# A change to a kernel

A Trainium2 kernel in raw Bass. Each change is traced through the code before it is run; then its result is given, and at the end why.

## The inputs

From the reference program:

~~~python
kernel_name = 'mk_conv_seq_d4_conv_nhwc768_r2_ee526c'
~~~

The reference program's inputs, by name, type and shape:

~~~text
x: float32 [2, 64, 64, 384]
L0_conv_w1: float32 [2, 8, 48, 48]
L0_conv_b1: float32 [2, 8, 48]
L0_conv_w2: float32 [2, 8, 48, 48]
L0_conv_b2: float32 [2, 8, 48]
L1_conv_ln1_g: float32 [384]
L1_conv_ln1_b: float32 [384]
L1_conv_ln2_g: float32 [384]
L1_conv_ln2_b: float32 [384]
L1_conv_w1: float32 [2, 8, 48, 48]
L1_conv_b1: float32 [2, 8, 48]
L1_conv_w2: float32 [2, 8, 48, 48]
L1_conv_b2: float32 [2, 8, 48]
L1_conv_mlp_w1: float32 [384, 1536]
L1_conv_mlp_b1: float32 [1536]
L1_conv_mlp_w2: float32 [1536, 384]
L1_conv_mlp_b2: float32 [384]
L2_conv_w1r: float32 [48, 48]
L2_conv_w1i: float32 [48, 48]
L2_conv_b1: float32 [48, 2]
L2_conv_w2r: float32 [48, 48]
L2_conv_w2i: float32 [48, 48]
L2_conv_b2: float32 [48, 2]
L3_conv_w1: float32 [8, 48, 48, 2]
L3_conv_b1: float32 [8, 48, 2]
L3_conv_w2: float32 [8, 48, 48, 2]
L3_conv_b2: float32 [8, 48, 2]
~~~

## The kernel

This version passes the check below. Parts that the changes do not touch are left out, as marked.

~~~python
from contextlib import ExitStack
import concourse.bass as bass
from concourse import mybir
ALU = mybir.AluOpType
ACT = mybir.ActivationFunctionType
F32 = mybir.dt.float32
F32R = mybir.dt.float32r
P = 128
BATCH, SIDE, CHANNELS = 2, 64, 384
BLOCKS, BLOCK = 8, 48
PAIR = 2 * BLOCK
PAIRS = CHANNELS // PAIR
HALF = SIDE // 2
HIDDEN = 4 * CHANNELS
KC, HC = CHANNELS // P, HIDDEN // P
TOKENS = 4 * P
TILES = BATCH * SIDE * SIDE // TOKENS
LAG = 2
WPART = 2 * CHANNELS
WPARTS = KC * HIDDEN // WPART
LAMBDA = 0.01
ONE_ROW = SIDE + BLOCK
ONE_GELU = 8.0
LN_EPS = 1e-5
LAYERS = 4
SPAN = BATCH * HALF
CHAN = 8
CHUNKS = BLOCK // CHAN
ROWCHUNK = 8
ROWCHUNKS = SIDE // ROWCHUNK
PARTS = 4
PART_ROWS = SIDE // PARTS
COLS = 8
RING = CHUNKS
AHEAD = 3
STATS = PAIRS + 1
SIGNS = 5
C_D1, C_D2, C_D2A, C_D2B, C_SIGN = [P * n for n in range(5)]
C_ID, C_D5, C_D5H, C_D6, C_COLS = [C_SIGN + SIGNS + P * n for n in range(5)]
ROWS = ONE_ROW + 1
MIX = SIDE + BLOCK
SECOND, BIAS = ROWS, ROWS + PAIR
W_COLS = BIAS + 1
MINUS = W_COLS
W_ALL = W_COLS + BLOCK
W_STEPS = 6
class Layer:
    def __init__(self, index, kh, forward, inverse, act, shrink, norm):
        self.index, self.kh, self.forward, self.inverse = index, kh, forward, inverse
        self.act, self.shrink, self.norm = act, shrink, norm
        self.full = kh == SIDE
        sizes = [6, 8, 8, 8, 8, 8, 8, 6, 6] if self.full else [8] * 8
        starts = [sum(sizes[:n]) for n in range(len(sizes))]
        self.groups = list(zip(starts, sizes))
        self.n = len(sizes)
        self.f1_at = [0, 1, 3, 5, 7, 8] if self.full else [0, 1, 3, 4, 6, 7]
        self.f5_at = [2, 3, 4, 5, 6, 7] if self.full else [1, 2, 3, 4, 5, 6]
    def column(self, slot):
        if slot >= SPAN:
            return slot - SPAN, C_D2B
        return slot, C_D2A if slot < BATCH else C_D2
LAYER = [Layer(0, SIDE, 1.0, 1.0 / SIDE, ACT.Relu, True, False),
# ... lines 63 to 65 left out
SEGMENTS = [(0, BLOCKS), (BLOCKS, 2 * BLOCKS), (2 * BLOCKS, 4 * BLOCKS)]
UNITS = LAYERS * PAIRS
def layer_of(g):
    return LAYER[g // BLOCKS]
def groups_before(g):
    return sum(LAYER[n // BLOCKS].n for n in range(g))
def shrunk_before(g):
    return sum(LAYER[n // BLOCKS].n for n in range(g) if LAYER[n // BLOCKS].shrink)
def buffer_of(unit):
    return unit % 3 if unit < 2 * PAIRS else (unit - 2 * PAIRS) % 3
def uses_before(unit):
    return sum(buffer_of(n) == buffer_of(unit) for n in range(unit))
def rows_at(g, t):
    if t == layer_of(g).n - 1:
        return g - 1, 0
    return g - 2, t + 1 if t < ROWCHUNKS - 1 else None
def iterate(engine, count, body):
    body(0, False)
    with engine.Fori(1, count - 1) as i:
        body(i, False)
    body(count - 1, True)
def first_of(i):
    return isinstance(i, int) and i == 0
def wait_past(engine, semaphore, value):
    if not isinstance(value, int) or value > 0:
        engine.wait_ge(semaphore, value)
def build(nc, x, consts, spectral, lncols, ln1, cols, w1, w2, b2, out):
    with ExitStack() as ctx:
        def sb(name, shape):
            return ctx.enter_context(nc.sbuf_tensor(name, shape, F32))
        def sbr(name, shape):
            return ctx.enter_context(nc.sbuf_tensor(name, shape, F32R))
        def sem(name):
            return ctx.enter_context(nc.semaphore(name))
        after = [nc.dram_tensor(f"after_{n}", (BATCH, SIDE * SIDE, CHANNELS), F32).ap() for n in range(4)]
        layer_in = [x, after[0], after[2], after[3]]
# ... lines 102 to 116 left out
        xs = [sb("xs0", [P, SIDE, PAIR])]
        with ExitStack() as scope:
            def sb(name, shape, dtype=F32):
                return scope.enter_context(nc.sbuf_tensor(name, shape, dtype))
            xs.extend([sb("xs1", [P, SIDE, PAIR]), sb("xs2", [P, SIDE, PAIR])])
            with nc.sbuf_tensor("wraw", [P, WPART], F32) as wraw:
# ... lines 123 to 133 left out
        with ExitStack() as scope:
            def sb(name, shape, dtype=F32):
                return scope.enter_context(nc.sbuf_tensor(name, shape, dtype))
            om = sb("om", [P, 2, 4, CHANNELS])
            mth = sb("mth", [P, 2, KC, TOKENS], F32R)
            with nc.sbuf_tensor("w1raw", [P, KC * HIDDEN], F32) as w1raw:
                pass
            w1l = sb("w1l", [P, KC * HIDDEN], F32R)
            b2row = sb("b2row", [P, CHANNELS])
            g = sb("g", [P, 2, TOKENS])
            sb("rest", [P, SIDE * PAIR - KC * HIDDEN - CHANNELS - 2 * TOKENS])
            xm = sb("xm", [P, 2, 4, CHANNELS])
            mt = sb("mt", [P, KC, TOKENS])
            sb("rest2", [P, SIDE * STATS * 6 + RING * CHAN * SIDE - 2 * 4 * CHANNELS - KC * TOKENS])
            with nc.sbuf_tensor("w2raw", [P, KC * HIDDEN], F32) as w2raw:
                pass
            w2l = sb("w2l", [P, KC * HIDDEN], F32R)
            w2h = sb("w2h", [P, KC * HIDDEN], F32R)
            gl = sb("gl", [P, 4, TOKENS], F32R)
            xh = sb("xh", [P, 2, 4, CHANNELS])
            mtl = sb("mtl", [P, 2, KC, TOKENS], F32R)
            gh = sb("gh", [P, 4, TOKENS], F32R)
        ps = ctx.enter_context(nc.psum_tensor("ps", [P, 8, 512], F32))
        F1_BANKS, F6_BANKS = (0, 1), (6, 7)
        F2_BANK, M1_BANK, M2_BANK, F5_BANK = 2, 3, 4, 5
        LAST_BANKS = (F5_BANK, M1_BANK)
        TURN_BANKS, MM1_BANKS, MM2_BANKS = (6, 7), (4, 5), (0, 1, 2, 3)
        s_first, s_second, s_const, s_wts = sem("s_first"), sem("s_second"), sem("s_const"), sem("s_wts")
        x_loaded = [sem(f"x_loaded{n}") for n in range(3)]
        stored = [sem(f"stored{n}") for n in range(3)]
# ... lines 164 to 169 left out
        res_ready, gap_clear, u_clear = sem("res_ready"), sem("gap_clear"), sem("u_clear")
# ... lines 171 to 176 left out
        w2_loaded, w2_high, w2_low = sem("w2_loaded"), sem("w2_high"), sem("w2_low")
        m_loaded = [sem("m_loaded0"), sem("m_loaded1")]
        m_stored = [sem("m_stored0"), sem("m_stored1")]
        st2_done, mv2_ready, rs2_step, rstd2_ready = sem("st2_done"), sem("mv2_ready"), sem("rs2_step"), sem("rstd2_ready")
        xh_ready, skip_ready = sem("xh_ready"), sem("skip_ready")
        turned, mt_ready, mt_high, mt_low = sem("turned"), sem("mt_ready"), sem("mt_high"), sem("mt_low")
        mm1_done, g_ready, g_high, g_low = sem("mm1_done"), sem("g_ready"), sem("g_high"), sem("g_low")
        mm2_done, om_ready = sem("mm2_done"), sem("om_ready")
        def basis(col, width=P):
            return const[:, col:col + width]
        ident = basis(C_ID)
        LOADS = 16 * BATCH * PARTS
        TURN_AT = 8
        def image(a, b, first, rows, unit):
            i = unit % PAIRS
            return a[b].rearrange("(h w) c -> w h c", w=SIDE)[:, first:first + rows, i * PAIR:(i + 1) * PAIR]
        def residual(g, first, rows):
            n = g % 2
            return xs[buffer_of(g // 2)][:, first:first + rows, n * BLOCK:(n + 1) * BLOCK]
        def channels(g, k):
            first = g % 2 * BLOCK + k * CHAN
            return xs[buffer_of(g // 2)][:, :, first:first + CHAN].rearrange("p h c -> p c h")
        def tile_view(a, n):
            return a.rearrange("b (n j p) c -> p (b n) j c", p=P, j=4)[:, bass.ds(n, 1)].rearrange("p o j c -> p (o j) c")
        block = ctx.enter_context(nc.Block())
        @block.sync
        def _(sp):
            def load_weights(unit):
                layer, i = unit // PAIRS, unit % PAIRS
                if unit >= 2:
                    sp.wait_ge(w_ready, W_STEPS * (unit - 1))
                sp.dma_start(wstage[:, unit % 2, :, :],
                             spectral[layer].rearrange("(g k) p n -> p g k n", k=2)[:, i]
                             ).then_inc(w_loaded[unit % 2], 16)
            def load_rows(unit, b, part):
                sp.dma_start(xs[buffer_of(unit)][b * SIDE:(b + 1) * SIDE, part * PART_ROWS:(part + 1) * PART_ROWS, :],
                             image(layer_in[unit // PAIRS], b, part * PART_ROWS, PART_ROWS, unit)
                             ).then_inc(x_loaded[buffer_of(unit)], 16)
            def load_unit(unit):
                for part in range(PARTS):
                    for b in range(BATCH):
                        load_rows(unit, b, part)
            def store_unit(unit):
                for part in range(PARTS):
                    sp.wait_ge(res_ready, ROWCHUNKS * (2 * unit + 1) + PART_ROWS // ROWCHUNK * (part + 1))
                    for b in range(BATCH):
                        sp.dma_start(image(layer_out[unit // PAIRS], b, part * PART_ROWS, PART_ROWS, unit),
                                     xs[buffer_of(unit)][b * SIDE:(b + 1) * SIDE,
                                                         part * PART_ROWS:(part + 1) * PART_ROWS, :]
                                     ).then_inc(stored[buffer_of(unit)], 16)
            def wait_stored(unit):
                sp.wait_ge(stored[buffer_of(unit)], LOADS * (uses_before(unit) + 1))
            def split_loads():
                for m in range(WPARTS):
                    if m:
                        sp.wait_ge(wpart_high, m)
                    sp.dma_start(wraw[:, :], w1[m // 2 * P:(m // 2 + 1) * P, m % 2 * WPART:(m % 2 + 1) * WPART]
                                 ).then_inc(wpart_loaded, 16)
            def units(first, last):
                for unit in range(first, last):
                    if unit + 2 < UNITS:
                        load_weights(unit + 2)
                    if unit == 2 * PAIRS - 1:
                        sp.wait_ge(f2_done, groups_before(2 * BLOCKS))
                        sp.dma_start(w2raw[:, :].rearrange("p (k n) -> p k n", k=HC),
                                     w2.rearrange("(k p) n -> p k n", p=P)).then_inc(w2_loaded, 16)
                    store_unit(unit)
                    if unit == 2 * PAIRS - 3:
                        wait_stored(unit)
                        sp.dma_start(w1raw[:, :].rearrange("p (k n) -> p k n", k=KC),
                                     w1.rearrange("(k p) n -> p k n", p=P)).then_inc(w1_loaded, 16)
                    elif unit + 3 < last:
                        wait_stored(unit)
                        if unit < PAIRS:
                            sp.wait_ge(st_done, SIDE * (unit + 1 if unit < PAIRS - 1 else STATS))
                        load_unit(unit + 3)
            def token_mlp_moves():
                wait_stored(2 * PAIRS - 2)
                wait_stored(2 * PAIRS - 1)
                for r in range(2):
                    sp.dma_start(xm[:, r], tile_view(after[1], r)).then_inc(m_loaded[r], 16)
                sp.dma_start(b2row[:, :], b2.partition_broadcast(P)).then_inc(s_wts, 16)
                def body(i, last):
                    for r in range(2):
                        if last and r == 1:
                            for n in range(2):
                                sp.wait_ge(m_stored[n], 16 * (TILES // 2 - 1))
                            for b in range(BATCH):
                                for part in range(PARTS if b == 0 else PARTS - 1):
                                    load_rows(2 * PAIRS, b, part)
                        sp.wait_ge(om_ready, 4 * (r + 1) + i * 8)
                        sp.dma_start(tile_view(after[2], 2 * i + r), om[:, r]).then_inc(m_stored[r], 16)
                        if not last:
                            sp.dma_start(xm[:, r], tile_view(after[1], 2 * i + (2 + r))).then_inc(m_loaded[r], 16)
                iterate(sp, TILES // 2, body)
                for r in range(2):
                    sp.wait_ge(m_stored[r], 16 * TILES // 2)
                load_rows(2 * PAIRS, 1, PARTS - 1)
            sp.dma_start(const[:, 0:C_D2], consts[:, 0:C_D2]).then_inc(s_first, 16)
            for n in range(2):
                sp.dma_start(xs[0][n * SIDE:(n + 1) * SIDE, :, 0:BLOCK], image(x, n, 0, SIDE, 0)[:, :, 0:BLOCK]
                             ).then_inc(x_first, 16)
            sp.dma_start(const[:, C_D2:C_ID], consts[:, C_D2:C_ID]).then_inc(s_second, 16)
            load_weights(0)
            for n in range(2):
                sp.dma_start(xs[0][n * SIDE:(n + 1) * SIDE, :, BLOCK:PAIR], image(x, n, 0, SIDE, 0)[:, :, BLOCK:PAIR]
                             ).then_inc(x_loaded[0], 16 * PARTS)
            sp.dma_start(const[:, C_ID:], consts[:, C_ID:]).then_inc(s_const, 16)
            load_unit(1)
            load_weights(1)
            load_unit(2)
            sp.dma_start(lnrow[:, :, :], ln1.rearrange("a c -> (a c)").partition_broadcast(P)
                         .rearrange("p (a c) -> p a c", a=2)).then_inc(s_wts, 16)
            sp.dma_start(lncol[:, :, :], lncols).then_inc(s_wts, 16)
            sp.dma_start(colp[:, :], cols).then_inc(s_wts, 16)
            split_loads()
            units(0, 2 * PAIRS)
# ... lines 294 to 300 left out
        def _(pe):
            def f1(g, k):
                L = layer_of(g)
# ... lines 304 to 306 left out
                elif L.norm:
                    pe.wait_ge(xn_ready, n - CHUNKS * (BLOCKS + 1) + 1)
                else:
                    pe.wait_ge(xt_ready, n + 1 - (CHUNKS * BLOCKS if L.index > 1 else 0))
                if n >= 2:
                    pe.wait_ge(z_ready, n - 1)
                for c in range(CHAN):
                    for a in range(2):
                        mm = pe.matmul(ps[a * SIDE:(a + 1) * SIDE, F1_BANKS[n % 2], c * SPAN:(c + 1) * SPAN],
                                       xn[:, n % RING, c, :], basis(C_D1 + a * SPAN, SPAN), start=True, stop=True)
                mm.then_inc(f1_done, 1)
            def f2(g, t):
                L = layer_of(g)
# ... lines 320 to 331 left out
            def m1(g, t):
                L = layer_of(g)
                unit = g // 2
                if t == 0 and g % 2 == 0:
                    pe.wait_ge(w_ready, W_STEPS * (unit + 1))
                n = groups_before(g) + t
                pe.wait_ge(zf_ready, n + 1)
                width = L.groups[t][1] * L.kh
                for rows in (slice(0, SIDE), slice(SIDE, ROWS)):
                    mm = pe.matmul(ps[rows, M1_BANK, 0:width], w[unit % 2][0:MIX, g % 2, rows],
                                   zf[0:MIX, n % 2, 0:width], start=True, stop=True)
                mm.then_inc(m1_done, 1)
            def m2(g, t):
                L = layer_of(g)
# ... lines 346 to 358 left out
            def f5(g, k, bank=F5_BANK, reuse=1):
                L = layer_of(g)
# ... lines 361 to 376 left out
            def f6(g, k):
                n = ROWCHUNKS * g + k
                if k == 0:
                    pe.wait_ge(v_ready, CHUNKS * (g + 1))
                if n >= 2:
                    pe.wait_ge(res_ready, n - 1)
                rows = slice(k * ROWCHUNK, (k + 1) * ROWCHUNK)
                for a in range(2):
                    mm = pe.matmul(ps[a * SIDE:(a + 1) * SIDE, F6_BANKS[n % 2], 0:ROWCHUNK * BLOCK],
                                   basis(C_D6 + a * SIDE, SIDE), v[:, g % 2, rows, :].rearrange("p h c -> p (h c)"),
                                   start=True, stop=True)
                mm.then_inc(f6_done, 1)
            def spectral(first, last):
                for k in range(CHUNKS):
                    f1(first, k)
                for g in range(first, last):
                    L = layer_of(g)
                    for t in range(L.n):
                        if t:
                            m1(g, t - 1)
                        elif g > first:
                            m1(g - 1, layer_of(g - 1).n - 1)
                        done, k = rows_at(g, t)
                        if done >= first and k is not None:
                            f6(done, k)
                        f2(g, t)
                        if t in L.f1_at and g + 1 < last:
                            f1(g + 1, L.f1_at.index(t))
                        if t in L.f5_at and g > first:
                            f5(g - 1, L.f5_at.index(t))
                        if t:
                            m2(g, t - 1)
                        elif g > first:
                            m2(g - 1, layer_of(g - 1).n - 1)
                g = last - 1
                m1(g, layer_of(g).n - 1)
                for k in range(1, 4):
                    f6(g - 1, k)
                m2(g, layer_of(g).n - 1)
                f6(g - 1, 4)
                for k in range(CHUNKS):
                    if k < 3:
                        f6(g - 1, 5 + k)
                    f5(g, k, LAST_BANKS[k % 2], 2)
                for k in range(ROWCHUNKS):
                    f6(g, k)
            def turn(r, i, k):
                if k == 0:
                    pe.wait_ge(xh_ready, 4 * (r + 1) + i * 8)
                if k >= 2:
                    pe.wait_ge(mt_ready, KC * r + k - 1 + i * (2 * KC))
                for j in range(4):
                    mm = pe.transpose(ps[:, TURN_BANKS[k % 2], j * P:(j + 1) * P],
                                      xh[:, r, j, k * P:(k + 1) * P], ident)
                mm.then_inc(turned, 1)
            def token_mlp():
                def first(r, i, n):
                    if n == 0:
                        pe.wait_ge(mt_low, KC * (r + 1) + i * (2 * KC))
                    if n >= 2:
                        pe.wait_ge(g_ready, HC * r + n - 1 + i * (2 * HC))
                    if r == 0 and first_of(i):
                        pe.wait_ge(w1_low, n + 1)
                    for k in range(KC):
                        at = slice(k * HIDDEN + n * P, k * HIDDEN + (n + 1) * P)
                        for m, (a, b) in enumerate([(w1h, mth), (w1h, mtl), (w1l, mth)]):
                            mm = pe.matmul(ps[:, MM1_BANKS[n % 2], :], a[:, at], b[:, r, k, :],
                                           start=k == 0 and m == 0, stop=k == KC - 1 and m == 2)
                    mm.then_inc(mm1_done, 1)
                def second(r, i, n):
                    pe.wait_ge(g_low, HC * r + n + 1 + i * (2 * HC))
                    if r == 0 and first_of(i):
                        pe.wait_ge(w2_low, n + 1)
                    if n == 0:
                        wait_past(pe, om_ready, 4 * r + i * 8)
                    at = slice(n * CHANNELS, (n + 1) * CHANNELS)
                    for j in range(4):
                        part = slice(j * P, (j + 1) * P)
                        for m, (a, b) in enumerate([(gh, w2h), (gh, w2l), (gl, w2h)]):
                            mm = pe.matmul(ps[:, MM2_BANKS[j], 0:CHANNELS], a[:, n % 4, part], b[:, at],
                                           start=n == 0 and m == 0, stop=n == HC - 1 and m == 2)
                        if n == HC - 1:
                            mm.then_inc(mm2_done, 1)
                def tile(r, i, following):
                    for t in range(HC + LAG):
                        if t < HC:
                            first(r, i, t)
                        if 0 <= t - TURN_AT < KC and following:
                            turn(*following, t - TURN_AT)
                        if t >= LAG:
                            second(r, i, t - LAG)
                def body(i, last):
                    tile(0, i, (1, i))
                    tile(1, i, None if last else (0, i + 1))
                for k in range(KC):
                    turn(0, 0, k)
                iterate(pe, TILES // 2, body)
# ... lines 474 to 480 left out
        def _(act):
            def f1(g, k):
                n = CHUNKS * g + k
                act.wait_ge(f1_done, n + 1)
                act.activation(z[:, g % 2, :, k * CHAN:(k + 1) * CHAN],
                               ps[:, F1_BANKS[n % 2], :].rearrange("p (c s) -> p s c", s=SPAN),
                               ACT.Copy, scale=layer_of(g).forward).then_inc(z_ready, 1)
            def normalise_row(r):
                if r == 0:
                    act.wait_ge(f1_done, CHUNKS * BLOCKS)
                    act.wait_ge(x_loaded[buffer_of(PAIRS)], LOADS * (uses_before(PAIRS) + 1))
                if r % ROWCHUNK == 0:
                    act.wait_ge(rstd_ready, r // ROWCHUNK + 1)
                act.activation(xn[:, :, :, r], xs[buffer_of(PAIRS)][:, r, 0:BLOCK].rearrange("p (k c) -> p k c", c=CHAN),
                               ACT.Identity, scale=rstd[:, r:r + 1], bias=shift[:, r:r + 1]).then_inc(rows_ready, 1)
            def f2(g, t):
                L = layer_of(g)
# ... lines 498 to 518 left out
            def m1(g, t):
                L = layer_of(g)
                n = groups_before(g) + t
                act.wait_ge(m1_done, n + 1)
                width = L.groups[t][1] * L.kh
                act.activation(h[0:ROWS, n % 2, 0:width], ps[0:ROWS, M1_BANK, 0:width],
                               L.act, bias=w[g // 2 % 2][0:ROWS, g % 2, BIAS:W_COLS]).then_inc(h_ready, 1)
            def f5(g, k, bank=F5_BANK):
                act.wait_ge(f5_done, CHUNKS * g + k + 1)
                if k == 0 and g >= 2:
                    act.wait_ge(f6_done, ROWCHUNKS * (g - 1))
                act.activation(v[:, g % 2, :, k * CHAN:(k + 1) * CHAN],
                               ps[:, bank, :].rearrange("p (c h) -> p h c", h=SIDE), ACT.Copy,
                               scale=layer_of(g).inverse).then_inc(v_ready, 1)
            def split(m):
                act.wait_ge(wpart_loaded, 16 * (m + 1))
                act.activation(w1h[:, m * WPART:(m + 1) * WPART], wraw[:, :], ACT.Copy).then_inc(wpart_high, 1)
            def spectral(first, last):
                if LAYER[first // BLOCKS].norm:
                    for r in range(SIDE):
                        normalise_row(r)
                for k in range(CHUNKS):
                    f1(first, k)
                for g in range(first, last):
                    L = layer_of(g)
                    for t in range(L.n):
                        if t:
                            m1(g, t - 1)
                        elif g > first:
                            m1(g - 1, layer_of(g - 1).n - 1)
                        f2(g, t)
                        if t in L.f1_at and g + 1 < last:
                            f1(g + 1, L.f1_at.index(t))
                        if t in L.f5_at and g > first:
                            f5(g - 1, L.f5_at.index(t))
                        if g == 1 and 1 <= t <= WPARTS:
                            split(t - 1)
                g = last - 1
                m1(g, layer_of(g).n - 1)
                for k in range(CHUNKS):
                    f5(g, k, LAST_BANKS[k % 2])
            def turn(r, i, k):
                if r == 0 and k == 0 and first_of(i):
                    act.wait_ge(s_wts, 48)
                act.wait_ge(turned, KC * r + k + 1 + i * (2 * KC))
                act.activation(mt[:, k, :], ps[:, TURN_BANKS[k % 2], :], ACT.Identity,
                               scale=colp[:, HC + k:HC + k + 1],
                               bias=colp[:, HC + KC + k:HC + KC + k + 1]).then_inc(mt_ready, 1)
            def token_mlp():
                def first(r, i, n):
                    act.wait_ge(mm1_done, HC * r + n + 1 + i * (2 * HC))
                    wait_past(act, g_low, HC * r + n - 1 + i * (2 * HC))
                    act.activation(g[:, n % 2, :], ps[:, MM1_BANKS[n % 2], :], ACT.Gelu,
                                   bias=colp[:, n:n + 1]).then_inc(g_ready, 1)
                    act.wait_ge(g_ready, HC * r + n + 1 + i * (2 * HC))
                    act.activation(gh[:, n % 4, :], g[:, n % 2, :], ACT.Copy).then_inc(g_high, 1)
                def tile(r, i, following):
                    for t in range(HC):
                        first(r, i, t)
                        if 0 <= t - TURN_AT < KC and following:
                            turn(*following, t - TURN_AT)
                def body(i, last):
                    tile(0, i, (1, i))
                    tile(1, i, None if last else (0, i + 1))
                act.wait_ge(w2_loaded, 16)
                for n in range(HC):
                    at = slice(n * CHANNELS, (n + 1) * CHANNELS)
                    act.activation(w2h[:, at], w2raw[:, at], ACT.Copy).then_inc(w2_high, 1)
                for k in range(KC):
                    turn(0, 0, k)
                iterate(act, TILES // 2, body)
            spectral(*SEGMENTS[0])
            spectral(*SEGMENTS[1])
            token_mlp()
            spectral(*SEGMENTS[2])
        @block.vector
        def _(dve):
            def m2(g, t):
                L = layer_of(g)
# ... lines 598 to 602 left out
                if L.shrink:
                    part = clamp[0:2 * L.kh, 0:size * BLOCK]
                    dve.tensor_scalar(part, data, LAMBDA, -LAMBDA, ALU.min, ALU.max).then_inc(clamped, 1)
                    dve.wait_ge(clamped, shrunk_before(g) + t + 1)
                    dve.tensor_tensor(to, turned, part.rearrange("p (s c) -> p c s", c=BLOCK),
# ... lines 608 to 610 left out
                else:
                    block = g - BLOCKS
                    if block == 0:
                        dve.wait_ge(s_wts, 48)
                    dve.tensor_copy(to, turned).then_inc(u_part, 1)
                    dve.wait_ge(u_part, block + 1)
# ... lines 617 to 619 left out
            def f6(g, k):
                n = ROWCHUNKS * g + k
                L = layer_of(g)
                if L.norm and k == 0:
                    dve.wait_ge(sum_ready, CHUNKS * (g - BLOCKS + 1))
                dve.wait_ge(f6_done, n + 1)
                to = residual(g, k * ROWCHUNK, ROWCHUNK)
                dve.tensor_tensor(to, ps[:, F6_BANKS[n % 2], 0:ROWCHUNK * BLOCK].rearrange("p (h c) -> p h c", c=BLOCK),
                                  to, ALU.add).then_inc(res_ready, 1)
                last = g >= BLOCKS - 2
                if L.index == 0 and (g % 2 or last):
                    dve.wait_ge(res_ready, n + 1)
                    if g == 1 and k == 0:
                        dve.wait_ge(wpart_high, WPARTS)
                    for r in range(k * ROWCHUNK, (k + 1) * ROWCHUNK):
                        data = xs[buffer_of(g // 2)][:, r, :]
                        if last:
                            data = data[:, g % 2 * BLOCK:(g % 2 + 1) * BLOCK]
                        dve.bn_stats(st[:, r, g - PAIRS + 1 if last else g // 2, :], data).then_inc(st_done, 1)
                    if g == BLOCKS - 1:
                        dve.wait_ge(st_done, (STATS - 1) * SIDE + (k + 1) * ROWCHUNK)
                        for r in range(k * ROWCHUNK, (k + 1) * ROWCHUNK):
                            dve.bn_aggr(mv[:, r, :], st[:, r].rearrange("p a b -> p (a b)")).then_inc(mv_ready, 1)
# ... lines 643 to 658 left out
            def split_first(n):
                if n == 0:
                    dve.wait_ge(w1_loaded, 16)
                    dve.wait_ge(wpart_high, WPARTS)
                low, raw, high = (a[:, :].rearrange("p (k n) -> p k n", k=KC)[:, :, n * P:(n + 1) * P]
                                  for a in (w1l, w1raw, w1h))
                dve.tensor_tensor(low, raw, high, ALU.subtract).then_inc(w1_low, 1)
            def spectral(first, last):
                norm = LAYER[first // BLOCKS].norm
                if norm:
                    for n in range(CHUNKS, CHUNKS + AHEAD):
                        centre(n)
                for g in range(first, last):
                    L = layer_of(g)
                    for t in range(L.n):
                        done, k = rows_at(g, t)
                        if done >= first and k is not None:
                            f6(done, k)
                        if t:
                            m2(g, t - 1)
                        elif g > first:
                            m2(g - 1, layer_of(g - 1).n - 1)
                        if norm and t in L.f1_at:
                            n = CHUNKS * (g + 1 - first) + L.f1_at.index(t) + AHEAD
                            if n < CHUNKS * (last - first):
                                centre(n)
                        if norm and 0 <= L.n * (g - last + 2) + t - 4 < HC:
                            split_first(L.n * (g - last + 2) + t - 4)
                g = last - 1
                for k in range(1, 4):
                    f6(g - 1, k)
                m2(g, layer_of(g).n - 1)
                for k in range(4, ROWCHUNKS):
                    f6(g - 1, k)
                for k in range(ROWCHUNKS):
                    f6(g, k)
            def statistics(r, i):
                dve.wait_ge(m_loaded[r], 16 + i * 16)
                for j in range(4):
                    dve.bn_stats(stat[:, j, :], xm[:, r, j, :]).then_inc(st2_done, 1)
                dve.wait_ge(st2_done, 4 * (r + 1) + i * 8)
                dve.tensor_copy(counts[:, :], stat[:, :, 0])
                for j in range(4):
                    dve.bn_aggr(mv2[:, r, j, :], stat[:, j, :]).then_inc(mv2_ready, 1)
            def normalise(r, i):
                dve.wait_ge(mv2_ready, 4 * (r + 1) + i * 8)
                dve.wait_ge(rstd2_ready, r + 1 + i * 2)
                for j in range(4):
                    dve.tensor_scalar(xh[:, r, j, :], xm[:, r, j, :], mv2[:, r, j, 0:1], rstd2[:, r, j:j + 1],
                                      ALU.subtract, ALU.mult).then_inc(xh_ready, 1)
            def split_input(r, i, k):
                dve.wait_ge(mt_ready, KC * r + k + 1 + i * (2 * KC))
                dve.tensor_copy(mth[:, r, k, :], mt[:, k, :]).then_inc(mt_high, 1)
                dve.wait_ge(mt_high, KC * r + k + 1 + i * (2 * KC))
                dve.tensor_tensor(mtl[:, r, k, :], mt[:, k, :], mth[:, r, k, :],
                                  ALU.subtract).then_inc(mt_low, 1)
            def split_second(n):
                dve.wait_ge(w2_high, n + 1)
                at = slice(n * CHANNELS, (n + 1) * CHANNELS)
                dve.tensor_tensor(w2l[:, at], w2raw[:, at], w2h[:, at], ALU.subtract).then_inc(w2_low, 1)
            def token_mlp():
                def split_hidden(r, i, n):
                    dve.wait_ge(g_high, HC * r + n + 1 + i * (2 * HC))
                    dve.tensor_tensor(gl[:, n % 4, :], g[:, n % 2, :], gh[:, n % 4, :],
                                      ALU.subtract).then_inc(g_low, 1)
                def results(r, i):
                    dve.wait_ge(skip_ready, r + 1 + i * 2)
                    wait_past(dve, m_stored[r], i * 16)
                    for j in range(4):
                        dve.wait_ge(mm2_done, 4 * r + j + 1 + i * 8)
                        dve.tensor_tensor(om[:, r, j, :], ps[:, MM2_BANKS[j], 0:CHANNELS], xm[:, r, j, :],
                                          ALU.add).then_inc(om_ready, 1)
                def tile(r, i, following):
                    for t in range(HC):
                        if r == 0 and first_of(i):
                            split_second(t)
                        split_hidden(r, i, t)
                        if following:
                            if t == TURN_AT - 5:
                                statistics(*following)
                            if t == TURN_AT - 3:
                                normalise(*following)
                            if 0 <= t - TURN_AT < KC:
                                split_input(*following, t - TURN_AT)
                    results(r, i)
                def body(i, last):
                    tile(0, i, (1, i))
                    tile(1, i, None if last else (0, i + 1))
                statistics(0, 0)
                normalise(0, 0)
                for k in range(KC):
                    split_input(0, 0, k)
                iterate(dve, TILES // 2, body)
            dve.memset(ps[HALF:SIDE, F2_BANK, :], 0.0).then_inc(gap_clear, 1)
            spectral(*SEGMENTS[0])
            spectral(*SEGMENTS[1])
            token_mlp()
            dve.wait_ge(om_ready, 4 * TILES)
            dve.memset(ps[HALF:SIDE, F2_BANK, :], 0.0).then_inc(gap_clear, 1)
            spectral(*SEGMENTS[2])
        @block.gpsimd
        def _(pool):
            pool.memset(power[:, :], -0.5).then_inc(rs_step, 1)
            pool.memset(eps[:, :], LN_EPS).then_inc(rs_step, 1)
            def weights(unit):
# ... lines 764 to 777 left out
                if gelu:
                    pool.tensor_scalar(row[:, :, imag:BIAS], one[:, :, imag:BIAS],
                                       const[0:ROWS, C_SIGN + 3:C_SIGN + 4], None, ALU.mult).then_inc(w_ready, 1)
                else:
                    pool.tensor_copy(row[:, :, imag:BIAS], one[:, :, imag:BIAS]).then_inc(w_ready, 1)
                pool.tensor_copy(row[:, :, BIAS:W_COLS], one[:, :, BIAS:W_COLS]).then_inc(w_ready, 1)
                pool.tensor_scalar(row[:, :, MINUS:W_ALL], one[:, :, imag:BIAS], const[0:ROWS, C_SIGN + 4:C_SIGN + 5],
                                   None, ALU.mult).then_inc(w_ready, 1)
            def turn(g, k):
                unit = g // 2
                if k == 0:
                    if g == 0:
                        pool.wait_ge(x_first, 16 * BATCH)
                    elif g % 2 == 0 or unit == 0:
                        pool.wait_ge(x_loaded[buffer_of(unit)], LOADS * (uses_before(unit) + 1))
                n = CHUNKS * g + k
                if n >= RING:
                    pool.wait_ge(f1_done, n - RING + 1)
                pool.tensor_copy(xn[:, n % RING], channels(g, k)).then_inc(xt_ready, 1)
            def keep(n):
                g, k = BLOCKS + n // CHUNKS, n % CHUNKS
                data, channel = channels(g, k), n * CHAN
                pool.wait_ge(f1_done, CHUNKS * BLOCKS + n + 1)
                scale = lnrow[:, 0, channel:channel + CHAN].unsqueeze(2).to_broadcast([P, CHAN, SIDE])
                pool.tensor_tensor(xn[:, n % RING], xn[:, n % RING], scale, ALU.mult).then_inc(gained, 1)
                pool.wait_ge(gained, n + 1)
                pool.tensor_tensor(data, data, xn[:, n % RING], ALU.add).then_inc(sum_ready, 1)
            def root(k):
                at = slice(k * ROWCHUNK, (k + 1) * ROWCHUNK)
                pool.wait_ge(mv_ready, (k + 1) * ROWCHUNK)
                pool.tensor_tensor(rstd[:, at], mv[:, at, 1], eps[:, :].to_broadcast([P, ROWCHUNK]), ALU.add).then_inc(rs_step, 1)
                pool.tensor_scalar(shift[:, at], mv[:, at, 0], -1.0, None, ALU.mult).then_inc(rs_step, 1)
                pool.wait_ge(rs_step, 4 + 3 * k)
                pool.tensor_tensor(rstd[:, at], rstd[:, at], power[:, :].to_broadcast([P, ROWCHUNK]), ALU.pow).then_inc(rs_step, 1)
                pool.wait_ge(rs_step, 5 + 3 * k)
                pool.tensor_tensor(shift[:, at], shift[:, at], rstd[:, at], ALU.mult).then_inc(rstd_ready, 1)
            def token_mlp():
                def root2(r, i):
                    pool.wait_ge(mv2_ready, 4 * (r + 1) + i * 8)
                    pool.tensor_tensor(rstd2[:, r, :], mv2[:, r, :, 1], eps[:, :].to_broadcast([P, 4]), ALU.add).then_inc(rs2_step, 1)
                    pool.wait_ge(rs2_step, r + 1 + i * 2)
                    pool.tensor_tensor(rstd2[:, r, :], rstd2[:, r, :], power[:, :].to_broadcast([P, 4]), ALU.pow).then_inc(rstd2_ready, 1)
                    pool.wait_ge(s_wts, 64)
                    pool.wait_ge(xh_ready, 4 * (r + 1) + i * 8)
                    pool.tensor_tensor(xm[:, r], xm[:, r], b2row[:, :].unsqueeze(1).to_broadcast([P, 4, CHANNELS]),
                                       ALU.add).then_inc(skip_ready, 1)
                with pool.Fori(0, TILES // 2) as i:
                    root2(0, i)
                    root2(1, i)
            def spectral(first, last):
                for g in range(first, last):
                    for k in range(CHUNKS):
                        if layer_of(g).norm:
                            keep(CHUNKS * (g - first) + k)
                        else:
                            turn(g, k)
                        if k == 2 and g % 2 and g > first + 1 and g + 1 < 4 * BLOCKS:
                            weights((g + 1) // 2)
                    if g == 0:
                        pool.wait_ge(s_second, 16)
                        weights(0)
                    if g == 1:
                        weights(1)
# ... lines 841 to 878 left out
def pack_spectral(w1, b1, w2, b2, one):
    import numpy as np
    t = np.zeros((BLOCKS, P, W_COLS), np.float32)
    for row in range(2):
        rows = slice(row * SIDE, row * SIDE + BLOCK)
        for to in range(2):
            t[:, rows, to * SIDE:to * SIDE + BLOCK] = w1[row ^ to]
            t[:, rows, SECOND + to * BLOCK:SECOND + (to + 1) * BLOCK] = w2[row ^ to]
        t[:, ONE_ROW, SECOND + row * BLOCK:SECOND + (row + 1) * BLOCK] = b2[row]
        t[:, rows, BIAS] = b1[row]
    t[:, ONE_ROW, BIAS] = one
    return t
def ln_columns(g, b):
    import numpy as np
    t = np.zeros((P, 2, BLOCKS), np.float32)
    for row in range(2):
        t[row * SIDE:row * SIDE + BLOCK, 0] = g.reshape(BLOCKS, BLOCK).T
    t[0:BLOCK, 1] = b.reshape(BLOCKS, BLOCK).T
    return t
def kernel(**inputs):
# ... lines 899 to 902 left out
    def all_blocks(t):
        return np.broadcast_to(t, (BLOCKS,) + t.shape)
# ... lines 905 to 927 left out
    args = [nc.dram_tensor(k, t.shape, mybir.dt.from_np(t.dtype), kind="ExternalInput").ap() for k, t in arrays.items()]
    out = nc.dram_tensor("out", (BATCH, SIDE * SIDE, CHANNELS), F32, kind="ExternalOutput").ap()
# ... lines 930 to 933 left out
~~~

## The check

Each version is built for the chip and then run in the instruction-level simulator with its race detector on. The run must end, and the outputs must be finite and agree with the reference within bounds. A version can fail by a data race, a semaphore race, a deadlock, NaN or inf, wrong values, a read of memory that it has not written, or a refusal by the build. The simulator fills memory that was never written with NaN and refuses most reads of bytes that still belong to an earlier tile. The race detector takes semaphore waits and drains, with what follows from them, as order. Queue order serves between TensorE's matmuls and transposes, except in the row-tile case below; on another engine it does not order a compute instruction's write after an earlier compute instruction's read, whatever the distance. It also counts as data races, when nothing orders them, two engines on one PSUM bank and 32-partition quadrant, reads included; two matmuls from different row tiles of one tiling mode into one bank and quadrant; and two Pool instructions in which different Q7 cores both read or both write the same 16 partitions, the cores being counted from each operand's start partition. A wait on an engine's compute instruction covers its earlier compute instructions. Most reads of SBUF or PSUM bytes last written under another tensor's name are refused, padding included.

## Change 1, to the kernel above

~~~diff
--- before.py
+++ after.py
@@ -135,7 +135,8 @@
             def sb(name, shape, dtype=F32):
                 return scope.enter_context(nc.sbuf_tensor(name, shape, dtype))
             om = sb("om", [P, 2, 4, CHANNELS])
-            mth = sb("mth", [P, 2, KC, TOKENS], F32R)
+            mth = [None, sb("mth1", [P, KC, TOKENS], F32R)]
+            mtl = [None, sb("mtl1", [P, KC, TOKENS], F32R)]
             with nc.sbuf_tensor("w1raw", [P, KC * HIDDEN], F32) as w1raw:
                 pass
             w1l = sb("w1l", [P, KC * HIDDEN], F32R)
@@ -151,7 +152,8 @@
             w2h = sb("w2h", [P, KC * HIDDEN], F32R)
             gl = sb("gl", [P, 4, TOKENS], F32R)
             xh = sb("xh", [P, 2, 4, CHANNELS])
-            mtl = sb("mtl", [P, 2, KC, TOKENS], F32R)
+            mth[0] = sb("mth0", [P, KC, TOKENS], F32R)
+            mtl[0] = sb("mtl0", [P, KC, TOKENS], F32R)
             gh = sb("gh", [P, 4, TOKENS], F32R)
         ps = ctx.enter_context(nc.psum_tensor("ps", [P, 8, 512], F32))
         F1_BANKS, F6_BANKS = (0, 1), (6, 7)
@@ -179,6 +181,7 @@
         m_stored = [sem("m_stored0"), sem("m_stored1")]
         st2_done, mv2_ready, rs2_step, rstd2_ready = sem("st2_done"), sem("mv2_ready"), sem("rs2_step"), sem("rstd2_ready")
         xh_ready, skip_ready = sem("xh_ready"), sem("skip_ready")
+        head_copied, tail_copied = sem("head_copied"), sem("tail_copied")
         turned, mt_ready, mt_high, mt_low = sem("turned"), sem("mt_ready"), sem("mt_high"), sem("mt_low")
         mm1_done, g_ready, g_high, g_low = sem("mm1_done"), sem("g_ready"), sem("g_high"), sem("g_low")
         mm2_done, om_ready = sem("mm2_done"), sem("om_ready")
@@ -196,8 +199,8 @@
         def channels(g, k):
             first = g % 2 * BLOCK + k * CHAN
             return xs[buffer_of(g // 2)][:, :, first:first + CHAN].rearrange("p h c -> p c h")
-        def tile_view(a, n):
-            return a.rearrange("b (n j p) c -> p (b n) j c", p=P, j=4)[:, bass.ds(n, 1)].rearrange("p o j c -> p (o j) c")
+        def tile_view(a, b, n):
+            return a[b].rearrange("(n j w) c -> w n j c", w=SIDE, j=4)[:, bass.ds(n, 1)].rearrange("w o j c -> w (o j) c")
         block = ctx.enter_context(nc.Block())
         @block.sync
         def _(sp):
@@ -208,10 +211,14 @@
                 sp.dma_start(wstage[:, unit % 2, :, :],
                              spectral[layer].rearrange("(g k) p n -> p g k n", k=2)[:, i]
                              ).then_inc(w_loaded[unit % 2], 16)
-            def load_rows(unit, b, part):
-                sp.dma_start(xs[buffer_of(unit)][b * SIDE:(b + 1) * SIDE, part * PART_ROWS:(part + 1) * PART_ROWS, :],
-                             image(layer_in[unit // PAIRS], b, part * PART_ROWS, PART_ROWS, unit)
+            def load_rows(unit, b, part, rows=PART_ROWS):
+                first = part * PART_ROWS
+                sp.dma_start(xs[buffer_of(unit)][b * SIDE:(b + 1) * SIDE, first:first + rows, :],
+                             image(layer_in[unit // PAIRS], b, first, rows, unit)
                              ).then_inc(x_loaded[buffer_of(unit)], 16)
+            def load_tile(r, n):
+                for b in range(BATCH):
+                    sp.dma_start(xm[b * SIDE:(b + 1) * SIDE, r], tile_view(after[1], b, n)).then_inc(m_loaded[r], 16)
             def load_unit(unit):
                 for part in range(PARTS):
                     for b in range(BATCH):
@@ -224,6 +231,9 @@
                                      xs[buffer_of(unit)][b * SIDE:(b + 1) * SIDE,
                                                          part * PART_ROWS:(part + 1) * PART_ROWS, :]
                                      ).then_inc(stored[buffer_of(unit)], 16)
+                    if unit == 2 * PAIRS - 1 and part == 1:
+                        sp.wait_ge(stored[buffer_of(unit)], LOADS * uses_before(unit) + 2 * 16 * BATCH)
+                        load_tile(1, 1)
             def wait_stored(unit):
                 sp.wait_ge(stored[buffer_of(unit)], LOADS * (uses_before(unit) + 1))
             def split_loads():
@@ -237,6 +247,11 @@
                     if unit + 2 < UNITS:
                         load_weights(unit + 2)
                     if unit == 2 * PAIRS - 1:
+                        for n in range(PAIRS, 2 * PAIRS - 1):
+                            wait_stored(n)
+                        for b in range(BATCH):
+                            sp.dma_start(xm[b * SIDE:(b + 1) * SIDE, 0, :, 0:CHANNELS - PAIR],
+                                         tile_view(after[1], b, 0)[:, :, 0:CHANNELS - PAIR]).then_inc(m_loaded[0], 16)
                         sp.wait_ge(f2_done, groups_before(2 * BLOCKS))
                         sp.dma_start(w2raw[:, :].rearrange("p (k n) -> p k n", k=HC),
                                      w2.rearrange("(k p) n -> p k n", p=P)).then_inc(w2_loaded, 16)
@@ -245,33 +260,31 @@
                         wait_stored(unit)
                         sp.dma_start(w1raw[:, :].rearrange("p (k n) -> p k n", k=KC),
                                      w1.rearrange("(k p) n -> p k n", p=P)).then_inc(w1_loaded, 16)
+                        sp.dma_start(b2row[:, :], b2.partition_broadcast(P)).then_inc(s_wts, 16)
                     elif unit + 3 < last:
                         wait_stored(unit)
                         if unit < PAIRS:
                             sp.wait_ge(st_done, SIDE * (unit + 1 if unit < PAIRS - 1 else STATS))
                         load_unit(unit + 3)
             def token_mlp_moves():
-                wait_stored(2 * PAIRS - 2)
                 wait_stored(2 * PAIRS - 1)
-                for r in range(2):
-                    sp.dma_start(xm[:, r], tile_view(after[1], r)).then_inc(m_loaded[r], 16)
-                sp.dma_start(b2row[:, :], b2.partition_broadcast(P)).then_inc(s_wts, 16)
                 def body(i, last):
                     for r in range(2):
                         if last and r == 1:
-                            for n in range(2):
-                                sp.wait_ge(m_stored[n], 16 * (TILES // 2 - 1))
-                            for b in range(BATCH):
-                                for part in range(PARTS if b == 0 else PARTS - 1):
-                                    load_rows(2 * PAIRS, b, part)
+                            sp.wait_ge(m_stored[0], 16 * BATCH * TILES // 2)
+                            sp.wait_ge(m_stored[1], 16 * BATCH * (TILES // 2 - 1))
+                            for part in range(PARTS):
+                                for b in range(BATCH):
+                                    load_rows(2 * PAIRS, b, part, PART_ROWS - (4 if part == PARTS - 1 else 0))
                         sp.wait_ge(om_ready, 4 * (r + 1) + i * 8)
-                        sp.dma_start(tile_view(after[2], 2 * i + r), om[:, r]).then_inc(m_stored[r], 16)
+                        for b in range(BATCH):
+                            sp.dma_start(tile_view(after[2], b, 2 * i + r), om[b * SIDE:(b + 1) * SIDE, r]
+                                         ).then_inc(m_stored[r], 16)
                         if not last:
-                            sp.dma_start(xm[:, r], tile_view(after[1], 2 * i + (2 + r))).then_inc(m_loaded[r], 16)
+                            load_tile(r, 2 * i + (2 + r))
                 iterate(sp, TILES // 2, body)
-                for r in range(2):
-                    sp.wait_ge(m_stored[r], 16 * TILES // 2)
-                load_rows(2 * PAIRS, 1, PARTS - 1)
+                sp.wait_ge(m_stored[1], 16 * BATCH * TILES // 2)
+                sp.wait_ge(tail_copied, 1)
             sp.dma_start(const[:, 0:C_D2], consts[:, 0:C_D2]).then_inc(s_first, 16)
             for n in range(2):
                 sp.dma_start(xs[0][n * SIDE:(n + 1) * SIDE, :, 0:BLOCK], image(x, n, 0, SIDE, 0)[:, :, 0:BLOCK]
@@ -440,7 +453,7 @@
                     for k in range(KC):
                         at = slice(k * HIDDEN + n * P, k * HIDDEN + (n + 1) * P)
                         for m, (a, b) in enumerate([(w1h, mth), (w1h, mtl), (w1l, mth)]):
-                            mm = pe.matmul(ps[:, MM1_BANKS[n % 2], :], a[:, at], b[:, r, k, :],
+                            mm = pe.matmul(ps[:, MM1_BANKS[n % 2], :], a[:, at], b[r][:, k, :],
                                            start=k == 0 and m == 0, stop=k == KC - 1 and m == 2)
                     mm.then_inc(mm1_done, 1)
                 def second(r, i, n):
@@ -580,13 +593,23 @@
                 def body(i, last):
                     tile(0, i, (1, i))
                     tile(1, i, None if last else (0, i + 1))
-                act.wait_ge(w2_loaded, 16)
-                for n in range(HC):
+                def split_second(n):
                     at = slice(n * CHANNELS, (n + 1) * CHANNELS)
                     act.activation(w2h[:, at], w2raw[:, at], ACT.Copy).then_inc(w2_high, 1)
+                act.wait_ge(res_ready, ROWCHUNKS * (2 * BLOCKS - 1) + 1)
+                act.activation(xm[:, 0, :, CHANNELS - PAIR:], xs[buffer_of(2 * PAIRS - 1)][:, 0:4, :],
+                               ACT.Copy).then_inc(head_copied, 1)
+                act.wait_ge(w2_loaded, 16)
+                for n in range(HC // 2):
+                    split_second(n)
                 for k in range(KC):
                     turn(0, 0, k)
+                for n in range(HC // 2, HC):
+                    split_second(n)
                 iterate(act, TILES // 2, body)
+                act.wait_ge(om_ready, 4 * TILES)
+                act.activation(xs[buffer_of(2 * PAIRS)][:, SIDE - 4:, :], om[:, 1, :, 0:PAIR],
+                               ACT.Copy).then_inc(tail_copied, 1)
             spectral(*SEGMENTS[0])
             spectral(*SEGMENTS[1])
             token_mlp()
@@ -692,8 +715,13 @@
                     f6(g - 1, k)
                 for k in range(ROWCHUNKS):
                     f6(g, k)
+                    if norm and k == 2:
+                        dve.wait_ge(head_copied, 1)
+                        statistics(0, 0)
+                if norm:
+                    normalise(0, 0)
             def statistics(r, i):
-                dve.wait_ge(m_loaded[r], 16 + i * 16)
+                dve.wait_ge(m_loaded[r], 16 * BATCH + i * (16 * BATCH))
                 for j in range(4):
                     dve.bn_stats(stat[:, j, :], xm[:, r, j, :]).then_inc(st2_done, 1)
                 dve.wait_ge(st2_done, 4 * (r + 1) + i * 8)
@@ -707,10 +735,12 @@
                     dve.tensor_scalar(xh[:, r, j, :], xm[:, r, j, :], mv2[:, r, j, 0:1], rstd2[:, r, j:j + 1],
                                       ALU.subtract, ALU.mult).then_inc(xh_ready, 1)
             def split_input(r, i, k):
+                if r == 1 and k == 0 and first_of(i):
+                    dve.wait_ge(stored[buffer_of(2 * PAIRS - 1)], LOADS * (uses_before(2 * PAIRS - 1) + 1))
                 dve.wait_ge(mt_ready, KC * r + k + 1 + i * (2 * KC))
-                dve.tensor_copy(mth[:, r, k, :], mt[:, k, :]).then_inc(mt_high, 1)
+                dve.tensor_copy(mth[r][:, k, :], mt[:, k, :]).then_inc(mt_high, 1)
                 dve.wait_ge(mt_high, KC * r + k + 1 + i * (2 * KC))
-                dve.tensor_tensor(mtl[:, r, k, :], mt[:, k, :], mth[:, r, k, :],
+                dve.tensor_tensor(mtl[r][:, k, :], mt[:, k, :], mth[r][:, k, :],
                                   ALU.subtract).then_inc(mt_low, 1)
             def split_second(n):
                 dve.wait_ge(w2_high, n + 1)
@@ -723,7 +753,7 @@
                                       ALU.subtract).then_inc(g_low, 1)
                 def results(r, i):
                     dve.wait_ge(skip_ready, r + 1 + i * 2)
-                    wait_past(dve, m_stored[r], i * 16)
+                    wait_past(dve, m_stored[r], i * (16 * BATCH))
                     for j in range(4):
                         dve.wait_ge(mm2_done, 4 * r + j + 1 + i * 8)
                         dve.tensor_tensor(om[:, r, j, :], ps[:, MM2_BANKS[j], 0:CHANNELS], xm[:, r, j, :],
@@ -744,8 +774,6 @@
                 def body(i, last):
                     tile(0, i, (1, i))
                     tile(1, i, None if last else (0, i + 1))
-                statistics(0, 0)
-                normalise(0, 0)
                 for k in range(KC):
                     split_input(0, 0, k)
                 iterate(dve, TILES // 2, body)
@@ -789,6 +817,8 @@
                     if g == 0:
                         pool.wait_ge(x_first, 16 * BATCH)
                     elif g % 2 == 0 or unit == 0:
+                        if unit == 2 * PAIRS:
+                            pool.wait_ge(tail_copied, 1)
                         pool.wait_ge(x_loaded[buffer_of(unit)], LOADS * (uses_before(unit) + 1))
                 n = CHUNKS * g + k
                 if n >= RING:
~~~

### Trace

1. Hunks in order.
   - `mth`, `mtl`: split into per-r tensors. mth1/mtl1 follow `om`; mth0/mtl0 take `mtl`'s old place.
   - Semaphores: `head_copied` and `tail_copied` added.
   - `tile_view`: takes b; partition = b*64+w, and j is an image row.
   - `load_rows`: optional `rows`. `load_tile`: new, two DMAs, +32 on m_loaded[r].
   - `store_unit(7)`: after part 1, waits on stored[1], then `load_tile(1, 1)`.
   - `units`, unit 7: waits for stores 4 to 6, then DMAs xm[0] channels 0:288. Unit 5 issues the b2row load.
   - `token_mlp_moves`: two stores per tile; unit 8 loads rows 0..59; waits on tail_copied.
   - PE: `b[r][:, k, :]`.
   - ACT: head copy xs1 to xm, w2h in two halves around the turns, tail copy om to xs0.
   - DVE: statistics(0,0) after f6(15,2), normalise(0,0) after f6(15,7), a stored wait in `split_input`, counts scaled by BATCH.
   - Pool: waits on tail_copied at unit 8.

2. Sizes in floats per partition. om = 2*4*384 = 3072, mth1 = mtl1 = 3*512 = 1536, sum 6144 = 64*96, exactly the old om+mth. mth0+mtl0 = 3072, the old mtl. Nothing later moves. om, mth1 and mtl1 therefore lie on xs1; w1l, b2row, g and rest (4608+384+1024+128 = 6144) lie on xs2.

3. Who holds xs1? buffer_of(7) = 7%3 = 1, so unit 7 is there until stored. Writers of the overlay: `split_input(1, 0, k)` on mth1/mtl1 and `results(0, 0)` on om. Is either early? In tile(0,0), `split_input(1,0,0)` runs at t=8 and first executes the wait on `stored[buffer_of(2 * PAIRS - 1)]` for 128*(2+1) = 384 (units 1, 4, 7). results(0,0) comes after t=11, later on the same engine. `split_input(0, ...)` touches only mth0/mtl0, outside xs1. ACT's read of xs1 is covered by DVE's `dve.wait_ge(head_copied, 1)`. The overlay is ordered.

4. What lies under xm? The allocation order of st and xn is in the left-out lines. Printed evidence: `wraw` opens right after xs2, and DVE's first bn_stats waits `wpart_high, WPARTS`, while Pool's `turn` has no such wait; so st (64*5*6 = 1920) is first, then xn (3072). xm[0] is floats 0..1535, all in st. xm[1] is 1536..3071, the end of st and xn floats 0..1151.

5. Can the head DMA hit live st? st is used only where `L.index == 0`, ending with bn_aggr in g=7. The DMA waits for stores 4 to 6, which follow res_ready of g≥8, later DVE instructions; a wait covers the earlier ones.

6. Can load_tile(1,1) hit live xn? Its stores waited for res_ready 8*15+2 and +4. DVE f6(15,0) waited `sum_ready` 6*8 = 48, so all keep steps are complete, and each of them waited f1_done. PE, Pool and DVE have finished with xn. The stored[1] wait is 128*2+64 = 320, exactly four 16-increment DMAs issued so far for unit 7. Tile 1 needs rows 4..7, inside part 0 (rows 0..15); units 4..6 were waited for. Under the Trainium skill's DMA page, full increments mean the data has landed.

7. Head contents. xm[b*64+w, 0, j, c] is row j of tile 0. DMA gives channels 0..287 (units 4, 5, 6); ACT copies xs1[:,0:4,:], channels 288..383, rows 0..3. ACT waits res_ready 8*15+1 = 121: DVE does f6(14,0..7) before f6(15,0), so both channel halves of rows 0..7 are final. DVE's concurrent f6(15,1) and (15,2) write rows 8..23, disjoint. Operands are [P,4,96] on both sides, fp32 SBUF, which ScalarE can read and write.

8. Does DVE stall at k=2 for ever? It needs m_loaded[0] ≥ 32 and head_copied. SP issues the head DMAs before its f2_done wait and before store_unit(7); their waits need res_ready only up to g=13. load_weights(9) needs w_ready 48, weights 0..7, the last called in g=13 (body partly left out). ACT reaches its head wait after f5(15,5), which PE issues before f6(15,0); DVE has already given 121. No cycle.

   Then normalise(0,0) needs rstd2_ready 1. Pool leaves spectral after keep 47, sees mv2_ready 4 and gives it. Pool then waits s_wts 64, and b2row is already issued.

9. statistics moved earlier writes stat, counts, mv2. None is listed in the second scope, so they are not overlays there. normalise(0,0) still follows f6(15,7), so xh and PE's transposes into banks 6 and 7 start after DVE's last read of those banks, as PSUM's bank × quadrant rule needs.

10. b2row at unit 5: `wait_stored(5)` frees xs2; floats 4608..4991 are clear of w1raw. The printed 48 waits on s_wts: DVE's are in m2 of g=8, before unit 5's stores can exist. ACT's in `turn` comes after res_ready 121, hence after DVE saw the three loads; b2row's fourth increment cannot substitute for a missing one.

11. ACT order: w2h 0..5, turns, w2h 6..11. The turns need xh_ready, which needs no w2_high. DVE's split_input(0,0,k) needs only mt_ready; split_second comes in tile(0,0). w2_high still counts 1..12 in n order. No cycle.

12. Loop counts. statistics: m_loaded[r] ≥ 32+32i. i=0: 32; the middle, i=4: 160; last, i=7: 256 = 8 tiles*32. Reloads of xm[r] follow om_ready 4(r+1)+8i, after the last read of xm[r]. results: m_stored[r] ≥ 32i, exactly the earlier stores. The tile formula `(n j w)` with j=4, w=64 gives n=16 = TILES, and load and store use the same permutation.

13. Tail. At last, r=1: m_stored[0] ≥ 256 (all even tiles, the last just issued), m_stored[1] ≥ 224. Tiles 0..14 are rows 0..59; loads cover 16+16+16+12 = 60 rows. Tile 15 is rows 60..63, channels 0..95, which ACT copies from om[:,1,:,0:96] after om_ready 64 into xs0[:,60:64]. buffer_of(8) = 0; unit 6 was stored before the head DMA, and that order reaches ACT through m_loaded, DVE and om_ready. x_loaded[0] still gets eight DMAs: 128*4 = 512, as Pool waits.

14. Who reads rows 60..63? Pool's turn(16,0), after `pool.wait_ge(tail_copied, 1)`; everything else follows from xt_ready. Does Pool's xn write now overtake xm or mt readers? tail_copied implies om_ready 64, so all DVE reads and PE matmuls are done, and banks 0..3 have been read. Does SP reuse xs1 too soon? It waits m_stored[1] 256 and tail_copied; the later loads (left out) come after token_mlp_moves.

15. Weighing: no fault was found. The riskiest access is the om/mth1/mtl1 overlay on unit 7's still-storing xs1, closed by `dve.wait_ge(stored[buffer_of(2 * PAIRS - 1)], ...)` at 384; next is the tail copy, closed by both tail_copied waits. The remaining doubt is the left-out allocation. The forecast is a pass.

Verdict before the run: it passes the check (chance of passing: 86 in 100).

### Result

The version passed the check. It also gave the right result on a Trainium2 chip.

## Why change 1 passed

A near version failed with a data race:

~~~text
RaceCondition: Single-core race (core 0)
WRITE(xs1) without proper synchronization with prior op READ(om) which is Activation instruction #988, but this WRITE is only synchronized with Activation instructions through #987. The current op is SDMA packets on HWDGE queue of SP (qSPDynamicHW) engines 0,1,2,3,4,5,6,7,8,9,10,11,12,13,14,15 (#223 on engine 0).
Prior Instruction I-21295 : ACT Activation wait:S[om_ready]>=64 out=[dt.float32@xs0_set+5760:[[6144, 128], [1, 384]]] in=[dt.float32@om_set+1536:[[3072, 128], [384, 4], [1, 96]], 0, 1, 0] func=ActivationFunctionType.Copy  update:S[tail_copied]++1
[cut]
~~~

From that version to this one:

~~~diff
--- before.py
+++ after.py
@@ -285,4 +285,5 @@
                 iterate(sp, TILES // 2, body)
                 sp.wait_ge(m_stored[1], 16 * BATCH * TILES // 2)
+                sp.wait_ge(tail_copied, 1)
             sp.dma_start(const[:, 0:C_D2], consts[:, 0:C_D2]).then_inc(s_first, 16)
             for n in range(2):
~~~

The change makes ACT a second reader of `om`: `act.activation(xs[buffer_of(2 * PAIRS)][:, SIDE - 4:, :], om[:, 1, :, 0:PAIR]`. `om` occupies floats 0..3071 of `xs1`, which is refilled for the third segment. The last stores and the tail copy both start from `om_ready` 64 and neither orders the other. So `sp.wait_ge(m_stored[1], 16 * BATCH * TILES // 2)` proves only that the stores have finished reading. `sp.wait_ge(tail_copied, 1)` ends `token_mlp_moves` and holds every later SP load until the copy is done.

The near version lacks only that line. Its message names the pair: a SP DMA's `WRITE(xs1)` against `READ(om)` by Activation #988, I-21295, while the write is synchronized with ACT only through #987. I-21295's input, `om_set+1536`, is `om[:, 1]`, and its update is `tail_copied`. The loading lines are left out; the write is likely unit 9, as `buffer_of(9)` is 1. Before the change only the store DMAs read `om` after DVE wrote it, so the `m_stored` waits were enough.

The deciding rule, that a buffer's overwriter must be ordered after each reader on another engine by semaphore waits or drains, with what follows from them, comes from the check as stated and from the message. Pool's `tail_copied` wait guards rows 60..63 of `xs0`, not `om`.

The trace in hindsight. Step 14 decided it: it asked whether SP reuses `xs1` too soon and closed that with `m_stored[1]` 256 and `tail_copied`; the near version's race is the case without the second. Step 15 ranked the tail copy only second, behind the `om`/`mth1`/`mtl1` overlay on the storing `xs1`, which the 384 wait does close. Recounted and right: 320 for the early tile load, 256 for the last `m_loaded`, 60 rows loaded, and 512 for `x_loaded[0]`. Step 4's placement of `st` and `xn` under `xm` rested on left-out lines, as did part of step 8 on the weights; the pass shows no race or stale read there in the simulator, and the chip run gave the right result.

To carry over. When a change adds a reader on another engine to a buffer whose bytes are later reloaded under another name, check that the reload's waits cover that reader, through its own semaphore or one that follows from it; a wait on a sibling reader released by the same event does not cover it.
